# A change to a kernel

A Trainium2 kernel in raw Bass. Each change is traced through the code before it is run; then its result is given, and at the end why.

## The inputs

From the reference program:

~~~python
kernel_name = 'mk_adj_resnorm_d4_adj_r2_1ef789'
~~~

The reference program's inputs, by name, type and shape:

~~~text
x: float32 [4096, 128]
adj: float32 [4096, 4096]
L0_gnn_W1: float32 [128, 128]
L0_gnn_f1: float32 [4096]
L0_gnn_W2: float32 [128, 128]
L0_gnn_f2: float32 [4096]
L1_gnn_weight: float32 [256, 128]
L2_gnn_W_msg: float32 [128, 128]
L2_gnn_b_msg: float32 [128]
L2_gnn_W_q: float32 [128, 128]
L2_gnn_W_k: float32 [128, 128]
L2_gnn_gate_bias: float32 []
L2_gnn_W_upd: float32 [256, 128]
L2_gnn_b_upd: float32 [128]
L2_gnn_ln_gamma: float32 [128]
L2_gnn_ln_beta: float32 [128]
L3_gnn_W: float32 [128, 128]
L3_gnn_b: float32 [128]
~~~

## The kernel

This version passes the check below. Parts that the changes do not touch are left out, as marked.

~~~python
from collections import namedtuple
from contextlib import ExitStack
import concourse.bass as bass
from concourse import mybir
P = 128
N = 4096
F = 128
NB = N // P
CH = 1024
NC = N // CH
CB = CH // P
SJ = 2
STEPS = NB // SJ
LOADS = 5
RING = 4
BANK = 512
HALVES = CH // BANK
HB = CB // HALVES
PASSES = 8
GATED = 6
AHEAD = 4
LONE_LOGITS = 5
A_EXP = 10
G_EXP = 12
Y_EXP = [3, -2, 0, -5, 5, 2, 5, 5]
Q_EXP, K_EXP = -3, 4
LN_EPS = 1e-5
G_RING = 4
ALU = mybir.AluOpType
ACT = mybir.ActivationFunctionType
AX = mybir.AxisListType.X
# ... lines 32 to 34 left out
UP, DOWN = [0, 1, 2, 3], [3, 2, 1, 0]
ORDER = {0: UP, 1: UP, 2: DOWN, 3: UP, 4: DOWN, 5: UP, 6: UP, 7: UP, 8: DOWN}
WHOLE = (1, 7)
HALF = (2, 3, 4, 5, 8)
AHEAD_OF = (1, 2, 3, 4, 7)
LATE = (4,)
SAVED_IN = {(2, 0): 1, (3, 0): 1, (3, 1): 1, (2, 3): 2, (1, 3): 2, (0, 3): 2, (0, 2): 4, (1, 0): 3, (2, 1): 3,
            (3, 2): 3, (1, 2): 4, (0, 1): 4, (3, 3): 3, (2, 2): 3, (1, 1): 2, (0, 0): 4}
SQUARE_SLOTS = 4
BIAS_STEPS = 7
GATED_ORDER = {0: [1, 2, 0, 3], 1: [0, 2, 3, 1], 2: [0, 1, 3, 2], 3: [0, 1, 2, 3]}
PER_CHUNK = {
    "rows": {1: 1, 2: 1, 3: 1, 4: 2, 5: 5, 6: 1, 7: 1, 8: 1},
    "x_T": {4: 1, 5: 1},
    "relu_z": {2: 1},
    "val": {1: 1, 3: 1, 4: 1, 5: 1},
    "nonlin": {6: 1, 7: 1, 8: 1},
    "resid": {6: 1, 8: 1},
    "root": {4: 1, 5: 1, 6: 2, 8: 1},
    "ln": {4: 1, 5: 1, 6: 1, 8: 1},
    "msg": {5: 1},
    "qk": {5: 2},
}
def nth(stage, p, k, run=0):
    per = PER_CHUNK[stage]
    return NC * sum(n for q, n in per.items() if q < p) + per[p] * k + run + 1
OWN, BOTH, TAIL = "own", "own and next, step by step", "own, then next"
GROUP = STEPS // NC
Block = namedtuple("Block", "p k i j mode")
def blocks_of(p):
    o = ORDER[p]
    both, last = (BOTH, TAIL) if p in AHEAD_OF else (OWN, OWN)
    if p == GATED:
        at = [(k, j, OWN) for k in range(NC) for j in GATED_ORDER[k]]
    elif p in WHOLE:
        at = [(0, 0, OWN), (0, 1, OWN), (0, 2, OWN), (1, 1, OWN), (0, 3, OWN), (1, 2, OWN), (1, 3, OWN), (1, 0, both),
              (2, 2, OWN), (2, 3, OWN), (2, 0, both), (2, 1, both), (3, 3, OWN), (3, 0, both), (3, 1, both),
              (3, 2, last)]
    else:
        at = [(1, 1, OWN), (0, 0, OWN), (1, 0, OWN if p in LATE else last), (2, 2, OWN), (2, 0, both), (2, 1, both),
              (3, 3, OWN), (3, 0, both), (3, 1, both), (3, 2, last)]
        if p - 1 in LATE:
            at.insert(3, (2, 3, OWN))
    return [Block(p, k, o[k], o[j], mode) for k, j, mode in at]
Step = namedtuple("Step", "n p k i j0")
Unit = namedtuple("Unit", "step p k use s first last")
def kept_steps(*steps):
    return [(i, (j * GROUP + t) * SJ) for i, j, t in steps]
IN_SQUARES, IN_X_T, IN_ROWS = RING, RING + SQUARE_SLOTS, RING + SQUARE_SLOTS + 2
KEPT = {3: dict(zip(kept_steps((1, 1, 1), (1, 1, 2), (1, 1, 3)), (IN_X_T + 1, IN_ROWS, IN_X_T))),
        7: dict(zip(kept_steps((0, 0, 3), (0, 3, 0), (0, 2, 2), (0, 2, 3), (1, 3, 1), (1, 3, 2)),
                    (IN_SQUARES, IN_SQUARES + 1, IN_SQUARES + 2, IN_SQUARES + 3, IN_X_T, IN_X_T + 1)))}
def plan():
    steps, units, kept = [], [], {}
    for p in range(1, PASSES + 1):
        for b in blocks_of(p):
            group = []
            for t in range(GROUP):
                at = (b.i, (b.j * GROUP + t) * SJ)
                if at in KEPT.get(p - 1, ()):
                    group.append(kept[at])
                    continue
                group.append(Step(len(steps), p, b.k, *at))
                steps.append(group[-1])
                if at in KEPT.get(p, ()):
                    kept[at] = group[-1]
            if p == GATED:
                units += [(st, p, b.k, "own", s) for st in group for s in range(SJ)]
            elif b.mode == BOTH:
# ... lines 104 to 108 left out
    key = [(p, k, use) for _, p, k, use, _ in units]
    first, last = {}, {}
    for n, x in enumerate(key):
        first.setdefault(x, n)
        last[x] = n
    return steps, [Unit(*unit, first[x] == n, last[x] == n) for n, (unit, x) in enumerate(zip(units, key))]
STREAM, UNITS = plan()
FIRST_USE, LAST_USE, LAST_IN_PASS, SUM_DONE = {}, {}, {}, {}
for _n, _u in enumerate(UNITS):
    FIRST_USE.setdefault(_u.step.n, _n)
    LAST_USE[_u.step.n] = _n
    if _u.p == _u.step.p:
        LAST_IN_PASS[_u.step.n] = _n
    SUM_DONE[_u.p, _u.k, _u.use] = _n
SLOT, HALVES_BEFORE, _holds = [], [], {}
for _st in STREAM:
    _kept = KEPT.get(_st.p, {})
    SLOT.append(_kept.get((_st.i, _st.j0), sum(s < RING for s in SLOT) % RING))
    HALVES_BEFORE.append(_holds.get(SLOT[-1]) if SLOT[-1] < RING else None)
    _holds[SLOT[-1]] = _st.n
PLAIN_BEFORE = [sum(st.p != GATED for st in STREAM[:n]) for n in range(len(STREAM) + 1)]
GATED_FROM = PLAIN_BEFORE.index(PLAIN_BEFORE[-1] - sum(st.p > GATED for st in STREAM))
SQUARED = [st.n for st in STREAM if SAVED_IN.get((st.i, st.j0 * P // CH)) == st.p]
SQUARED_BEFORE = [sum(n < m for n in SQUARED) for m in range(len(STREAM) + 1)]
SECOND_USES = [n for n, u in enumerate(UNITS) if u.p != u.step.p]
SAVED = sorted((p, k) for p, k, use in SUM_DONE if use == "next")
LAST_GATED = 10 + GATED
LENGTH = {0: 1, 1: 4, 2: 3, 3: 4, 4: 8, 5: 11, 6: 32, 7: 4, 8: 10, LAST_GATED: 15}
def timing(p, k):
    return LAST_GATED if (p, k) == (GATED, NC - 1) else p
def epilogues():
    out = [(0, k, k) for k in range(NC)]
    for p in range(1, PASSES + 1):
        for k in range(NC):
            q, kk, before = out[-1]
            out.append((p, k, max(SUM_DONE[p, k, "own"] + 1, before + LENGTH[timing(q, kk)])))
    return out[:-1]
EPILOGUES = epilogues()
def epilogue_by_unit():
    at = {}
    for p, k in SAVED:
        at.setdefault(SUM_DONE[p, k, "next"] + 1, []).append((p, k, "save"))
    for p, k, start in EPILOGUES:
        for t in range(LENGTH[timing(p, k)] + 1):
            at.setdefault(start + t, []).append((p, k, t))
    return at
DUE_AT = epilogue_by_unit()
THE_END = max(DUE_AT)
def build(nc, adj, x, xt, W1, f1, W2, f2, Wcat, W_msg, b_msg, W_qT, W_kT, gate_bias, W_upd, b_upd, ln_g,
          ln_b, W3, b3, out):
    with ExitStack() as ctx:
        def sb(name, shape, dt=F32):
            return ctx.enter_context(nc.sbuf_tensor(name, shape, dt))
        def sem(name):
            return ctx.enter_context(nc.semaphore(name))
        a_ring = sb("a_ring", [P, LOADS, SJ, CH])
# ... lines 165 to 170 left out
        squares = sb("squares", [P, SQUARE_SLOTS, SJ * CH])
        qT_hi, qT_lo, kT_hi, kT_lo = [squares[:, t, :].bitcast(F16) for t in range(SQUARE_SLOTS)]
        gates = sb("gates", [P, G_RING, CH])
        z_T = sb("z_T", [P, CH])
        val = sb("val", [P, CB, F])
        tmp = sb("tmp", [P, CB, F])
        tmp_T = tmp[:, :, :].rearrange("p b f -> p (b f)")
# ... lines 178 to 180 left out
        moments = sb("moments", [P, CB, 2])
        stats = sb("stats", [P, 3, CB])
        neg_half = sb("neg_half", [P, CB])
        ident = sb("ident", [P, P])
# ... lines 185 to 188 left out
        f1c, f2c = sb("f1c", [P, NB]), sb("f2c", [P, NB])
        bmsg, gbias = sb("bmsg", [P, 1]), sb("gbias", [P, 1])
        gam, bet = sb("gam", [P, F]), sb("bet", [P, F])
        ones, b3_rows = sb("ones", [P, P], BF16), sb("b3_rows", [P, F], BF16)
# ... lines 193 to 195 left out
        acc = ctx.enter_context(nc.psum_tensor("acc", [P, 2, CH], F32))
        spare = ctx.enter_context(nc.psum_tensor("spare", [P, CH], F32))
        rows = ctx.enter_context(nc.psum_tensor("rows", [P, CB, F], F32))
# ... lines 199 to 210 left out
        s_rows, s_xT = sem("rows_written"), sem("x_T_saved")
        s_zt, s_val, s_nl = sem("z_T_ready"), sem("val_ready"), sem("nonlinearity_done")
        s_res = sem("residual_added")
        s_bn, s_moments, s_var = sem("ln_bn"), sem("ln_moments"), sem("ln_var")
# ... lines 215 to 223 left out
        saved_squares = nc.dram_tensor("saved_squares", (NC, STEPS, P, SJ, CH), F32, kind="Internal").ap()
        small = [(w2[:], W2), (w3[:], W3), (wmsg[:], W_msg), (wqT, W_qT),
                 (wkT, W_kT), (wcat[:, :, :], Wcat.rearrange("(t k) n -> k t n", t=2)),
                 (wupd[:, :, :], W_upd.rearrange("(t k) n -> k t n", t=2)), (f1c[:], f1), (f2c[:], f2),
                 (bmsg[:], b_msg.rearrange("(k a) -> k a", a=1)), (gbias[:], gate_bias.partition_broadcast(P)),
                 (bupd, b_upd.partition_broadcast(P)), (gam[:], ln_g.partition_broadcast(P)),
                 (bet[:], ln_b.partition_broadcast(P)), (b3r, b3.partition_broadcast(P))]
        SMALL = 16 * len(small)
        def blk(t, b):
            return t[:, b * P:(b + 1) * P]
        def over_blocks(v):
            return v[:, :].unsqueeze(1).to_broadcast([P, CB, F])
        def over_features(v):
            return v.unsqueeze(2).to_broadcast([P, CB, F])
        def x_chunk(p, k):
            i = ORDER[p][k]
            return x_rows[:, i * CB:(i + 1) * CB, :]
        def x_T_chunk(p, k):
            i = ORDER[p][k]
            return x_T[:, i * CH:(i + 1) * CH]
        def y_chunk(y, p, k):
            i = ORDER[p][k]
            return y[:, p % 2, i * CH:(i + 1) * CH]
        def flat(v):
            return v.rearrange("p b f -> p (b f)")
        def y_ready(p, j):
            return NC * p + ORDER[p].index(j) + 1
        def epilogue(stages, since, until):
            for n in range(since, until + 1):
                for p, k, t in DUE_AT.get(n, []):
                    for stage in stages.get(timing(p, k), {}).get(t, []):
                        stage(p, k)
            return max(since, until + 1)
        def freed(st):
            return LAST_USE[HALVES_BEFORE[st.n]] + 1 if HALVES_BEFORE[st.n] is not None else 0
        def lead(st):
            n = LAST_IN_PASS[st.n - RING] + 1 if st.n >= RING else 0
            return max(n, FIRST_USE[st.n] - RING) if any(n <= u < FIRST_USE[st.n] for u in SECOND_USES) else n
        def halves_free(eng, st, used):
# ... lines 263 to 265 left out
            elif n >= IN_ROWS:
                eng.wait_ge(s_wqk_product, 1)
                eng.wait_ge(s_bias, 2 * BIAS_STEPS)
            elif n >= IN_X_T and st.p > GATED:
                eng.wait_ge(s_rows, nth("rows", GATED, NC - 1))
            elif IN_SQUARES <= n < IN_X_T and st.p > GATED:
                eng.wait_ge(s_lg, NB * NC)
            elif IN_SQUARES <= n < IN_X_T:
                for t in range(SQUARE_SLOTS):
                    eng.wait_ge(s_stored[t], 16 * len(SQUARED) // SQUARE_SLOTS)
        def loaded(st):
            return a_ring[:, st.n % LOADS, :, :]
# ... lines 278 to 291 left out
        def half(v, h):
            return v[:, h * HB:(h + 1) * HB, :]
        def half_T(v, h):
            return v[:, h * BANK:(h + 1) * BANK]
        def last(stage, n):
            return nth(stage, PASSES, NC - 1) - 1 + n
        def part(i):
            return gates[:, i, :]
        def gated_index(st, s):
            return (st.n - GATED_FROM) * SJ + s
        def square_slot(st):
            return SQUARED_BEFORE[st.n] % SQUARE_SLOTS
        def slot_free(u):
            before = STREAM[GATED_FROM + u // SJ - RING]
            return LAST_USE[before.n] + 1 - (SJ - 1 - u % SJ if before.p == GATED else 0)
        def in_idle_sums(u):
            return u % NB >= LONE_LOGITS and (u - LONE_LOGITS) % 2 == 0
        def logits_of(u):
            return acc[:, (u // NB + 1) % 2, :] if in_idle_sums(u) else spare[:, :]
        def logits_before(u):
            v = u - 1
            while v >= 0 and in_idle_sums(v) != in_idle_sums(u):
                v -= 1
            return v if in_idle_sums(u) is False or v // NB == u // NB else -1
        def takes_over(p, k):
            return (p - 1, NC - 1 - k) in SAVED
        def back(p):
            return 2.0 ** -((G_EXP if p == GATED else A_EXP) + Y_EXP[p - 1])
        def buffers_free(eng, p, k):
            if p == PASSES and k:
                eng.wait_ge(s_ln, nth("ln", p, k - 1))
            elif p == GATED and k:
                eng.wait_ge(s_rows, nth("rows", p, k - 1))
            else:
                eng.wait_ge(s_y, NC * p + k)
            if p in (4, 5) and (p, k) != (4, 0):
                q, kk = (p, k - 1) if k else (p - 1, NC - 1)
                eng.wait_ge(s_xT, nth("x_T", q, kk))
        def low_half_made(eng, n, s):
            if STREAM[n].p == GATED:
                eng.wait_ge(s_glo, gated_index(STREAM[n], s) + 1)
            else:
                eng.wait_ge(s_alo, PLAIN_BEFORE[n] + 1)
        def y_source(p, k):
            if p in (2, 5):
                return flat(rows[:, :, :])
            if p == 7:
                return xn_T
            return flat(val[:, :, :]) if p in (1, 3) else flat(x_chunk(p, k))
        block = ctx.enter_context(nc.Block())
        @block.sync
        def _(sp):
            def load(st):
                if st.n >= LOADS:
                    before = STREAM[st.n - LOADS]
                    if before.p == GATED:
                        sp.wait_ge(s_g, gated_index(before, SJ - 1) + 1)
                    else:
                        sp.wait_ge(s_alo, PLAIN_BEFORE[before.n] + 1)
                        if before.n in SQUARED:
                            sp.wait_ge(s_save, SQUARED_BEFORE[before.n] + 1)
                source = adj
                if st.p == GATED:
                    source = saved_squares
                    if st.n == GATED_FROM:
                        for t in range(SQUARE_SLOTS):
                            sp.wait_ge(s_stored[t], 16 * len(SQUARED) // SQUARE_SLOTS)
                sp.dma_start(loaded(st), source[st.i, st.j0 // SJ]).then_inc(s_a[st.n % LOADS], 16)
                if st.n >= LOADS and before.n in SQUARED:
                    sp.dma_start(saved_squares[before.i, before.j0 // SJ],
                                 squares[:, square_slot(before), :].rearrange("p (s c) -> p s c", s=SJ)
                                 ).then_inc(s_stored[square_slot(before)], 16)
            for ic in range(NC):
                sp.dma_start(x_chunk(0, ic), x[:, ic * CB:(ic + 1) * CB, :]).then_inc(s_x[ic], 16)
                load(STREAM[ic])
            for st in STREAM[NC:]:
                load(st)
            for h in range(HALVES):
                sp.wait_ge(s_ln, last("ln", h + 1))
                first = ORDER[PASSES][NC - 1] * CB + h * HB
                sp.dma_start(out[:, first:first + HB, :], x_rows[:, first:first + HB, :]).then_inc(s_last_out, 16)
            sp.wait_ge(s_out, 16 * (NC - 1))
            sp.wait_ge(s_last_out, 16 * HALVES)
        @block.tensor
        def _(pe):
            def transposes(source):
                for b in range(CB):
                    last = pe.transpose(rows[:, b, :], source(b), ident[:, :])
                last.then_inc(s_rows, 1)
            def by_node(*terms, blocks=range(CB), begins=True):
                for b in blocks:
                    for t, (left, right) in enumerate(terms):
                        last = pe.matmul(rows[:, b, :], blk(left, b), right, start=(begins and t == 0),
                                         stop=(t == len(terms) - 1 and (begins or b % HB == HB - 1)))
                last.then_inc(s_rows, 1)
            def bias(row, halves=range(HALVES)):
                pe.wait_ge(s_bias, 2 * BIAS_STEPS)
                for h in halves:
                    pe.matmul(half(rows, h), ones[:, :], row[:, :].unsqueeze(1).to_broadcast([P, HB, F]), start=True,
                              stop=False)
            def by_feature(weight, right):
                for h in range(HALVES):
                    last = pe.matmul(flat(rows[:, :, :])[:, h * BANK:(h + 1) * BANK], weight,
                                     right[:, h * BANK:(h + 1) * BANK], start=True, stop=True)
                last.then_inc(s_rows, 1)
            def project(p, k):
                if p == 2:
                    pe.wait_ge(s_zrelu, nth("relu_z", p, k))
# ... lines 400 to 417 left out
                else:
                    bias(b3_rows)
                    by_node((z_T, w3[:, :]), begins=False)
            def x_transposes(p, k):
                pe.wait_ge(s_ln, nth("ln", p, k))
                transposes(lambda b: x_chunk(p, k)[:, b, :])
            def messages(p, k):
                pe.wait_ge(s_xT, nth("x_T", p, k))
                by_feature(wmsg[:], x_T_chunk(p, k))
            def query_key_weights(p, k):
                if k == 0:
                    pe.wait_ge(s_small, SMALL)
                    pe.matmul(spare[:, :F], wqT, wkT, start=True, stop=True).then_inc(s_wqk_product, 1)
            def queries(p, k):
                pe.wait_ge(s_msg, nth("msg", p, k))
                by_feature(w_qk[:], tmp_T)
            def message_rows(p, k):
                pe.wait_ge(s_qk, nth("qk", p, k, 1))
                transposes(lambda b: blk(tmp_T, b))
            stages = {
                1: {2: [project, query_key_weights]},
                2: {2: [project]},
                3: {2: [project]},
                4: {2: [project], 8: [x_transposes]},
                5: {2: [project], 6: [x_transposes], 7: [messages], 8: [queries], 10: [message_rows]},
                6: {3: [project]},
                7: {1: [project]},
                8: {3: [project]},
                LAST_GATED: {2: [project]},
            }
            at = 0
            def blocks_in(unit):
                return range(SJ) if unit.s is None else [unit.s]
            def high_products(unit, halves=range(HALVES)):
                st = unit.step
                y_pass = unit.p - 1 if unit.use == "own" else unit.p
                sums = acc[:, unit.k % 2, :] if unit.use == "own" else spare[:, :]
                for s in blocks_in(unit):
                    begins = unit.first and s == (unit.s or 0)
                    for y in (y_hi, y_lo):
                        for h in halves:
                            mm = pe.matmul(sums[:, h * BANK:(h + 1) * BANK], blk(y[:, y_pass % 2, :], st.j0 + s),
                                           slot(a_hi, st)[:, s, h * BANK:(h + 1) * BANK],
                                           start=(begins and y is y_hi), stop=False)
                return mm
            def low_products(unit, halves=range(HALVES)):
                st = unit.step
                y_pass = unit.p - 1 if unit.use == "own" else unit.p
                sums = acc[:, unit.k % 2, :] if unit.use == "own" else spare[:, :]
                for s in blocks_in(unit):
                    for h in halves:
                        mm = pe.matmul(sums[:, h * BANK:(h + 1) * BANK], blk(y_hi[:, y_pass % 2, :], st.j0 + s),
                                       slot(a_lo, st)[:, s, h * BANK:(h + 1) * BANK],
                                       start=False, stop=(unit.last and s == SJ - 1))
                return mm
            def logit(u):
# ... lines 474 to 478 left out
                if u % NB == LONE_LOGITS:
                    pe.wait_ge(s_zt, NC * (GATED - 1) + st.k)
                if j % CB == 0 and st.k == 0:
                    pe.wait_ge(s_qk, nth("qk", 5, ORDER[5].index(j // CB), 1 if u == 0 else 0))
                if u % NB == 0 and st.k:
                    pe.wait_ge(s_qk, nth("qk", 5, ORDER[5].index(st.i), 1))
                for t, (k, q) in enumerate([(kT_hi, qT_hi), (kT_hi, qT_lo), (kT_lo, qT_hi)]):
                    for h in range(HALVES):
                        mm = pe.matmul(logits_of(u)[:, h * BANK:(h + 1) * BANK], blk(k, j),
# ... lines 488 to 490 left out
            for n, unit in enumerate(UNITS[:-GROUP]):
# ... lines 492 to 494 left out
                st = unit.step
                if st.p == GATED:
                    pe.wait_ge(s_ghi, gated_index(st, unit.s) + 1)
                elif FIRST_USE[st.n] == n:
# ... lines 499 to 507 left out
                high_products(unit).then_inc(s_hi_used, 1)
                if st.p == GATED:
                    pe.wait_ge(s_glo, gated_index(st, unit.s) + 1)
                elif FIRST_USE[st.n] == n:
# ... lines 512 to 514 left out
            def half_step(t, h):
                unit = UNITS[t - GROUP]
                if h == 0:
                    pe.wait_ge(s_ahi, PLAIN_BEFORE[unit.step.n] + 1)
                high_products(unit, [h])
                if h == 0:
                    pe.wait_ge(s_alo, PLAIN_BEFORE[unit.step.n] + 1)
                return low_products(unit, [h])
            def project_half(h):
                pe.wait_ge(s_zt, NC * PASSES - 1 + h + 1)
                bias(b3_rows, [h])
                by_node((z_T, w3[:, :]), blocks=range(h * HB, (h + 1) * HB), begins=False)
# ... lines 527 to 534 left out
        def _(act):
            act.dma_start(w1[:], W1).then_inc(s_w1, 16)
            def evacuate(p, k):
                if not takes_over(p, k):
                    act.wait_ge(s_unit, SUM_DONE[p, k, "own"] + 1)
                    buffers_free(act, p, k)
                    act.activation(z_T[:, :], acc[:, k % 2, :], ACT.Copy, scale=back(p)).then_inc(s_zt, 1)
            def save_sums(p, k):
                i = ORDER[p][k]
                act.wait_ge(s_unit, SUM_DONE[p, k, "next"] + 1)
                act.wait_ge(s_zt, NC * (p - 1) + k + 1)
                act.activation(part(i), spare[:, :], ACT.Copy, scale=back(p + 1)).then_inc(s_saved, 1)
            def relu_z(p, k):
                act.wait_ge(s_zt, NC * (p - 1) + k + 1)
                act.activation(z_T[:, :], z_T[:, :], ACT.Relu).then_inc(s_zrelu, 1)
            def y_high(p, k):
                if p == 0:
                    act.wait_ge(s_x[k], 16)
                elif p in (2, 5):
                    act.wait_ge(s_rows, nth("rows", p, k, PER_CHUNK["rows"][p] - 1))
                elif p == 7:
                    act.wait_ge(s_nl, nth("nonlin", p, k))
                elif p in (1, 3):
                    act.wait_ge(s_val, nth("val", p, k))
                else:
                    act.wait_ge(s_ln, nth("ln", p, k, PER_CHUNK["ln"][p] - 1))
                act.activation(y_chunk(y_hi, p, k), y_source(p, k), ACT.Copy, scale=2.0 ** Y_EXP[p]).then_inc(s_yhi, 1)
            def save_x_T(p, k):
                act.wait_ge(s_rows, nth("rows", p, k, 1))
                act.activation(x_T_chunk(p, k), flat(rows[:, :, :]), ACT.Copy).then_inc(s_xT, 1)
            def save_m_T(p, k):
                act.wait_ge(s_rows, nth("rows", p, k, 2))
                act.activation(tmp_T, flat(rows[:, :, :]), ACT.Identity, bias=bmsg[:, 0:1]).then_inc(s_msg, 1)
            def save_w_qk(p, k):
                if k == 0:
                    act.wait_ge(s_wqk_product, 1)
                    act.activation(w_qk[:], spare[:, :F], ACT.Copy).then_inc(s_wqk, 1)
            def qk_high(run, dst, exp):
                def go(p, k):
                    i = ORDER[p][k]
                    if k == 0 and not run:
                        for t in range(SQUARE_SLOTS):
                            act.wait_ge(s_stored[t], 16 * len(SQUARED) // SQUARE_SLOTS)
                    if run:
                        act.wait_ge(s_rows, nth("rows", p, k, 3))
                    else:
                        act.wait_ge(s_msg, nth("msg", p, k))
                    act.activation(dst[:, i * CH:(i + 1) * CH], flat(rows[:, :, :]) if run else tmp_T, ACT.Copy,
                                   scale=2.0 ** exp).then_inc(s_qkhi, 1)
                return go
            def relu(p, k):
                act.wait_ge(s_rows, nth("rows", p, k))
                act.activation(val[:, :, :], rows[:, :, :], ACT.Relu).then_inc(s_nl, 1)
            def normalise_first(blocks):
                def go(p, k):
                    act.wait_ge(s_shift, 2 * k + 1)
                    for b in blocks:
                        op = act.activation(xn[:, b, :], val[:, b, :], ACT.Identity, bias=stats[:, 2, b:b + 1],
                                            scale=stats[:, 1, b:b + 1])
                    if blocks[-1] % HB == HB - 1:
                        op.then_inc(s_first, 1)
                return go
            def normalise_again(blocks):
                def go(p, k):
                    act.wait_ge(s_shift, min(2 * k + 2, 2 * NC - 1))
                    for b in blocks:
                        op = act.activation(x_chunk(p, k)[:, b, :], val[:, b, :], ACT.Identity,
                                            bias=stats[:, 2, b:b + 1], scale=stats[:, 1, b:b + 1])
                    if b == CB - 1:
                        op.then_inc(s_ln, 1)
                return go
            def silu(p, k):
                act.wait_ge(s_rows, nth("rows", p, k))
                act.activation(xn_T, flat(rows[:, :, :]), ACT.Silu).then_inc(s_nl, 1)
            stages = {
                0: {0: [y_high]},
                1: {0: [evacuate], 1: [save_w_qk], 2: [y_high]},
                2: {0: [evacuate, relu_z], 2: [y_high]},
                3: {0: [evacuate], 3: [y_high]},
                4: {0: [evacuate], 6: [y_high], 8: [save_x_T]},
                5: {0: [evacuate], 6: [save_x_T], 7: [save_m_T], 8: [qk_high(0, kT_hi, K_EXP)],
                    9: [qk_high(1, qT_hi, Q_EXP)], 10: [y_high]},
                6: {1: [evacuate], 5: [relu], 13: [normalise_first([0, 1])], 14: [normalise_first([2, 3])],
                    15: [normalise_first([4, 5])], 16: [normalise_first([6, 7])], 26: [normalise_again([0, 1])],
                    27: [normalise_again([2, 3])], 28: [normalise_again([4, 5])], 29: [normalise_again([6, 7])],
                    30: [y_high]},
                7: {0: [evacuate], 2: [silu], 3: [y_high]},
                8: {0: [evacuate], 3: [silu]},
                LAST_GATED: {0: [evacuate], 4: [relu], 12: [normalise_again(range(CB))], 15: [y_high]},
            }
            for p in AHEAD_OF:
                stages[p]["save"] = [save_sums]
            at = 0
            def split_high(st):
                act.wait_ge(s_a[st.n % LOADS], 16 * (st.n // LOADS + 1))
                halves_free(act, st, s_hi_used)
                if HALVES_BEFORE[st.n] is not None:
                    low_half_made(act, HALVES_BEFORE[st.n], SJ - 1)
                act.activation(slot(a_hi, st), loaded(st), ACT.Copy, scale=2.0 ** A_EXP).then_inc(s_ahi, 1)
                if st.n in SQUARED:
                    n = SQUARED_BEFORE[st.n]
                    if n >= SQUARE_SLOTS:
                        act.wait_ge(s_stored[square_slot(st)], 16 * (n // SQUARE_SLOTS))
                    act.activation(squares[:, square_slot(st), :].rearrange("p (s c) -> p s c", s=SJ), loaded(st),
                                   ACT.Square).then_inc(s_save, 1)
            def gate_high(u):
                st = STREAM[GATED_FROM + u // SJ]
                act.wait_ge(s_g, u + 1)
                act.wait_ge(s_hi_used, slot_free(u))
                low_half_made(act, st.n - RING, u % SJ)
                act.activation(slot(a_hi, st)[:, u % SJ, :], gates[:, u % G_RING, :], ACT.Copy).then_inc(s_ghi, 1)
            for st in STREAM:
                if st.p != GATED:
                    at = epilogue(stages, at, lead(st))
                    split_high(st)
                    continue
                for s in range(SJ):
# ... lines 652 to 656 left out
                    elif u == 0:
                        act.wait_ge(s_zt, NC * (GATED - 1) - 1)
                    act.activation(gates[:, u % G_RING, :], logits_of(u), ACT.Sigmoid, bias=gbias[:, 0:1],
                                   scale=2.0 ** -(Q_EXP + K_EXP) * F ** -0.5).then_inc(s_pr, 1)
                    if u >= 1:
                        gate_high(u - 1)
# ... lines 663 to 665 left out
            for h in range(HALVES):
# ... lines 667 to 669 left out
                act.activation(half_T(z_T, h), half_T(acc[:, (NC - 1) % 2, :], h), ACT.Copy,
                               scale=back(PASSES)).then_inc(s_zt, 1)
                act.wait_ge(s_rows, last("rows", h + 1))
                act.activation(half_T(xn_T, h), half_T(flat(rows[:, :, :]), h), ACT.Silu).then_inc(s_nl, 1)
        @block.vector
        def _(dve):
            def take_over(p, k):
                if takes_over(p, k):
                    i = ORDER[p][k]
                    dve.wait_ge(s_unit, SUM_DONE[p, k, "own"] + 1)
                    buffers_free(dve, p, k)
                    dve.wait_ge(s_saved, SAVED.index((p - 1, ORDER[p - 1].index(i))) + 1)
                    dve.scalar_tensor_tensor(out=z_T[:, :], in0=acc[:, k % 2, :], scalar=back(p), in1=part(i),
                                             op0=ALU.mult, op1=ALU.add).then_inc(s_zt, 1)
            def y_low(p, k):
                dve.wait_ge(s_yhi, NC * p + k + 1)
                dve.scalar_tensor_tensor(out=y_chunk(y_lo, p, k), in0=y_source(p, k), scalar=2.0 ** Y_EXP[p],
                                         in1=y_chunk(y_hi, p, k), op0=ALU.mult, op1=ALU.subtract).then_inc(s_y, 1)
            def values(p, k):
                i = ORDER[p][k]
                dve.wait_ge(s_rows, nth("rows", p, k))
                if p == 1 and k == 0:
                    dve.wait_ge(s_small, SMALL)
                if p in (1, 3):
                    right, op = over_features((f1c if p == 1 else f2c)[:, i * CB:(i + 1) * CB]), ALU.mult
                else:
                    right, op = x_chunk(p, k), ALU.add
                dve.tensor_tensor(val[:, :, :], rows[:, :, :], right, op).then_inc(s_val, 1)
            def split_bias(src, dst, done):
                def after(n):
                    dve.wait_ge(s_bias, done + n)
# ... lines 701 to 711 left out
            def split_biases(p, k):
                if k == 0:
                    dve.wait_ge(s_small, SMALL)
                    dve.wait_ge(s_rows, nth("rows", 1, NC - 1))
                    dve.memset(bupd_rows, 0.0).then_inc(s_zeroed, 1)
                    dve.wait_ge(s_zeroed, 3)
                    split_bias(bupd, bupd_rows, 0)
                    split_bias(b3r, b3_rows, BIAS_STEPS)
            def residual(p, k):
                dve.wait_ge(s_nl, nth("nonlin", p, k))
                dve.tensor_tensor(val[:, :, :], xn[:, :, :], x_chunk(p, k), ALU.add).then_inc(s_res, 1)
            def block_stats(blocks):
                for b in blocks:
                    dve.bn_stats(bn[:, b, :], val[:, b, :]).then_inc(s_bn, 1)
            def join_stats(blocks, before):
                dve.wait_ge(s_bn, before + len(blocks))
                for b in blocks:
                    dve.bn_aggr(moments[:, b, :], bn[:, b, :]).then_inc(s_moments, 1)
                dve.wait_ge(s_moments, before + len(blocks))
                first, end = blocks[0], blocks[-1] + 1
                dve.tensor_scalar(stats[:, 0, first:end], moments[:, first:end, 1], LN_EPS, None,
                                  ALU.add).then_inc(s_var, 1)
            def moments_of(blocks, before):
                block_stats(blocks)
                join_stats(blocks, before)
            def some_stats(ready, stage, blocks):
                def go(p, k):
                    dve.wait_ge(ready, nth(stage, p, k))
                    block_stats(blocks)
                return go
            def all_stats(run):
                def go(p, k):
                    join_stats(range(CB), CB * (nth("root", p, k, run) - 1))
                return go
            def gamma_half(h):
                def go(p, k):
                    dve.wait_ge(s_first, HALVES * k + h + 1)
                    dve.tensor_tensor(half(xn, h), half(xn, h), gam[:, :].unsqueeze(1).to_broadcast([P, HB, F]),
                                      ALU.mult).then_inc(s_scaled, 1)
                return go
            def residual_half(h):
                def go(p, k):
                    dve.wait_ge(s_xb, k + 1)
                    dve.wait_ge(s_scaled, HALVES * k + h + 1)
                    op = dve.tensor_tensor(half(val, h), half(xn, h), half(x_chunk(p, k), h), ALU.add)
                    if h == HALVES - 1:
                        op.then_inc(s_res, 1)
                return go
            def ln_moments(run, ready, stage):
                def go(p, k):
                    dve.wait_ge(ready, nth(stage, p, k))
                    moments_of(range(CB), CB * (nth("root", p, k, run) - 1))
                return go
            def normalise_blocks(blocks, dst, n):
                dve.wait_ge(s_root, n)
                for b in blocks:
                    op = dve.tensor_scalar(dst(b), val[:, b, :], moments[:, b, 0:1], stats[:, 1, b:b + 1], ALU.subtract,
                                           ALU.mult)
                op.then_inc(s_ln, 1)
            def normalise(p, k):
                normalise_blocks(range(CB), lambda b: x_chunk(p, k)[:, b, :], nth("root", p, k))
            def add_beta(p, k):
                dve.wait_ge(s_rows, nth("rows", p, k, 1))
                dve.tensor_tensor(x_chunk(p, k), x_chunk(p, k), over_blocks(bet), ALU.add).then_inc(s_xb, 1)
            def times_gamma(p, k):
                for b in range(CB):
                    dve.scalar_tensor_tensor(out=xn[:, b, :], in0=val[:, b, :], scalar=moments[:, b, 0:1], in1=gam[:, :],
                                             op0=ALU.subtract, op1=ALU.mult).then_inc(s_scaled, 1)
            def affine_residual(p, k):
                dve.wait_ge(s_root, nth("root", p, k, 0))
                dve.wait_ge(s_xb, k + 1)
                for b in range(CB):
                    dve.wait_ge(s_scaled, HALVES * (NC - 1) + b + 1)
                    op = dve.scalar_tensor_tensor(out=val[:, b, :], in0=xn[:, b, :], scalar=stats[:, 1, b:b + 1],
                                                  in1=x_chunk(p, k)[:, b, :], op0=ALU.mult, op1=ALU.add)
                op.then_inc(s_res, 1)
            def shift(run):
                def go(p, k):
                    dve.wait_ge(s_root, nth("root", p, k, run))
                    dve.scalar_tensor_tensor(out=stats[:, 2, :], in0=moments[:, :, 0], scalar=-1.0, in1=stats[:, 1, :],
                                             op0=ALU.mult, op1=ALU.mult).then_inc(s_shift, 1)
                return go
            def qk_low(run, hi, lo, exp):
                def go(p, k):
                    i = ORDER[p][k]
                    dve.wait_ge(s_qkhi, nth("qk", p, k, run))
                    dve.scalar_tensor_tensor(out=lo[:, i * CH:(i + 1) * CH],
                                             in0=flat(rows[:, :, :]) if run else tmp_T, scalar=2.0 ** exp,
                                             in1=hi[:, i * CH:(i + 1) * CH], op0=ALU.mult,
                                             op1=ALU.subtract).then_inc(s_qk, 1)
                return go
            stages = {
                0: {0: [y_low]},
                1: {0: [take_over], 1: [values], 2: [y_low]},
                2: {0: [take_over], 2: [y_low, split_biases]},
                3: {0: [take_over], 2: [values], 3: [y_low]},
                4: {0: [take_over], 2: [values, ln_moments(0, s_val, "val"), normalise], 6: [y_low]},
                5: {0: [take_over], 2: [values], 3: [ln_moments(0, s_val, "val"), normalise],
                    8: [qk_low(0, kT_hi, kT_lo, K_EXP)], 9: [qk_low(1, qT_hi, qT_lo, Q_EXP)], 10: [y_low, add_beta]},
                6: {6: [some_stats(s_nl, "nonlin", [0, 1])], 7: [some_stats(s_nl, "nonlin", [2, 3])],
                    8: [some_stats(s_nl, "nonlin", [4, 5])], 9: [some_stats(s_nl, "nonlin", [6, 7]), all_stats(0)],
                    11: [shift(0)], 16: [gamma_half(0)], 17: [residual_half(0)], 18: [gamma_half(1)],
                    19: [residual_half(1)], 20: [some_stats(s_res, "resid", [0, 1, 2, 3])],
                    21: [some_stats(s_res, "resid", [4, 5, 6, 7])], 22: [all_stats(1)], 24: [shift(1)], 31: [y_low]},
                7: {3: [y_low]},
                8: {0: [take_over], 5: [residual], 6: [ln_moments(0, s_res, "resid")], 7: [normalise]},
                LAST_GATED: {5: [ln_moments(0, s_nl, "nonlin")], 6: [times_gamma], 7: [affine_residual],
                    9: [ln_moments(1, s_res, "resid")], 11: [shift(1)], 15: [y_low]},
            }
            at = 0
            def split_low(st):
                dve.wait_ge(s_ahi, PLAIN_BEFORE[st.n] + 1)
                halves_free(dve, st, s_unit)
                dve.scalar_tensor_tensor(out=slot(a_lo, st), in0=loaded(st), scalar=2.0 ** A_EXP, in1=slot(a_hi, st),
                                         op0=ALU.mult, op1=ALU.subtract).then_inc(s_alo, 1)
            def gate_low(u):
                st = STREAM[GATED_FROM + u // SJ]
                dve.wait_ge(s_ghi, u + 1)
                dve.wait_ge(s_unit, slot_free(u))
                dve.tensor_tensor(slot(a_lo, st)[:, u % SJ, :], gates[:, u % G_RING, :], slot(a_hi, st)[:, u % SJ, :],
                                  ALU.subtract).then_inc(s_glo, 1)
            for st in STREAM:
                if st.p != GATED:
                    at = epilogue(stages, at, lead(st))
                    split_low(st)
                    continue
                for s in range(SJ):
                    u = gated_index(st, s)
                    at = epilogue(stages, at, FIRST_USE[st.n] + s - AHEAD + 1)
                    dve.wait_ge(s_pr, u + 1)
                    dve.wait_ge(s_a[st.n % LOADS], 16 * (st.n // LOADS + 1))
                    dve.scalar_tensor_tensor(out=gates[:, u % G_RING, :], in0=gates[:, u % G_RING, :],
                                             scalar=2.0 ** G_EXP, in1=loaded(st)[:, s, :], op0=ALU.mult,
                                             op1=ALU.mult).then_inc(s_g, 1)
                    if u >= 1:
                        gate_low(u - 1)
                    if u == NB * NC - 1:
                        gate_low(u)
            epilogue(stages, at, THE_END)
            def moments_half(h):
                dve.wait_ge(s_nl, last("nonlin", h + 1))
                dve.tensor_tensor(half(val, h), half(xn, h), half(x_chunk(PASSES, NC - 1), h),
                                  ALU.add).then_inc(s_res, 1)
                dve.wait_ge(s_res, last("resid", h + 1))
                moments_of(range(h * HB, (h + 1) * HB), CB * last("root", 0) + h * HB)
            def normalise_half(h):
                first = ORDER[PASSES][NC - 1] * CB
                normalise_blocks(range(h * HB, (h + 1) * HB), lambda b: x_rows[:, first + b, :], last("root", h + 1))
            moments_half(0)
            normalise_half(0)
            moments_half(1)
            normalise_half(1)
        @block.gpsimd
        def _(pool):
            pool.memset(ident[:, :], 0.0).then_inc(s_id0, 1)
            pool.wait_ge(s_id0, 1)
            pool.affine_select(out=ident[:, :], in_=ident[:, :], compare_op=ALU.not_equal, fill=1.0, base=0,
                               pattern=[[-1, P]], channel_multiplier=1).then_inc(s_id, 1)
            pool.memset(ones[:, :], 1.0).then_inc(s_zeroed, 1)
            pool.memset(b3_rows[:, :], 0.0).then_inc(s_zeroed, 1)
            pool.memset(neg_half[:, :], -0.5).then_inc(s_exponent, 1)
            def root_of(blocks, n):
                first, end = blocks[0], blocks[-1] + 1
                pool.wait_ge(s_var, n)
                pool.tensor_tensor(stats[:, 1, first:end], stats[:, 0, first:end], neg_half[:, first:end],
                                   ALU.pow).then_inc(s_root, 1)
            def root(run):
                def go(p, k):
                    if p > GATED or (p == GATED and (run or k)):
                        pool.wait_ge(s_ln, NC * (p - 4) + k if p == GATED else NC * 3)
                    root_of(range(CB), nth("root", p, k, run))
                return go
            def store(p, k):
                i = ORDER[p][k]
                pool.wait_ge(s_ln, nth("ln", p, k))
                pool.dma_start(out[:, i * CB:(i + 1) * CB, :], x_chunk(p, k)).then_inc(s_out, 16)
            stages = {4: {2: [root(0)]}, 5: {3: [root(0)]}, 6: {9: [root(0)], 22: [root(1)]}, 8: {6: [root(0)], 7: [store]},
                      LAST_GATED: {5: [root(0)], 9: [root(1)]}}
            at = 0
            pool.wait_ge(s_alo, RING)
            for dst, src in small:
                pool.dma_start(dst, src).then_inc(s_small, 16)
            pool.wait_ge(s_exponent, 1)
            epilogue(stages, at, THE_END)
            for h in range(HALVES):
                root_of(range(h * HB, (h + 1) * HB), last("root", h + 1))
def kernel(**inputs):
    import numpy as np
    import concourse.bacc as bacc
    from concourse.bass_utils import run_bass_kernel_spmd
    def columns(v):
        return np.ascontiguousarray(v.reshape(NB, P).T)
    adj = np.asarray(inputs["adj"])
    x = np.asarray(inputs["x"])
    laid_out = {
        "adj": np.ascontiguousarray(adj.reshape(NC, CH, STEPS, SJ, P).transpose(0, 2, 4, 3, 1)),
        "x": np.ascontiguousarray(x.reshape(NB, P, F).transpose(1, 0, 2)),
        "xt": np.ascontiguousarray(x.T),
        "W1": np.asarray(inputs["L0_gnn_W1"]), "f1": columns(np.asarray(inputs["L0_gnn_f1"])),
        "W2": np.asarray(inputs["L0_gnn_W2"]), "f2": columns(np.asarray(inputs["L0_gnn_f2"])),
        "Wcat": np.asarray(inputs["L1_gnn_weight"]),
        "W_msg": np.asarray(inputs["L2_gnn_W_msg"]), "b_msg": np.asarray(inputs["L2_gnn_b_msg"]),
        "W_qT": np.ascontiguousarray(np.asarray(inputs["L2_gnn_W_q"]).T),
        "W_kT": np.ascontiguousarray(np.asarray(inputs["L2_gnn_W_k"]).T),
# ... lines 916 to 922 left out
    for name, a in laid_out.items():
        arrays[f"{name}_dram"] = a
        args[name] = nc.dram_tensor(f"{name}_dram", a.shape, mybir.dt.from_np(a.dtype), kind="ExternalInput").ap()
    args["out"] = nc.dram_tensor("out_dram", (P, NB, F), F32, kind="ExternalOutput").ap()
# ... lines 927 to 930 left out
~~~

## The check

Each version is built for the chip and then run in the instruction-level simulator with its race detector on. The run must end, and the outputs must be finite and agree with the reference within bounds. A version can fail by a data race, a semaphore race, a deadlock, NaN or inf, wrong values, a read of memory that it has not written, or a refusal by the build. The simulator fills memory that was never written with NaN and refuses most reads of bytes that still belong to an earlier tile.

## Change 1, to the kernel above

~~~diff
--- before.py
+++ after.py
@@ -70,6 +70,10 @@
         at = [(0, 0, OWN), (0, 1, OWN), (0, 2, OWN), (1, 1, OWN), (0, 3, OWN), (1, 2, OWN), (1, 3, OWN), (1, 0, both),
               (2, 2, OWN), (2, 3, OWN), (2, 0, both), (2, 1, both), (3, 3, OWN), (3, 0, both), (3, 1, both),
               (3, 2, last)]
+        if p == 1:
+            at = [(0, 0, OWN), (0, 1, OWN), (0, 2, OWN), (0, 3, OWN), (1, 1, OWN), (1, 2, OWN), (1, 0, both),
+                  (1, 3, OWN), (2, 0, both), (2, 2, OWN), (2, 3, OWN), (2, 1, both), (3, 3, OWN), (3, 0, both),
+                  (3, 1, both), (3, 2, last)]
     else:
         at = [(1, 1, OWN), (0, 0, OWN), (1, 0, OWN if p in LATE else last), (2, 2, OWN), (2, 0, both), (2, 1, both),
               (3, 3, OWN), (3, 0, both), (3, 1, both), (3, 2, last)]
@@ -132,10 +136,10 @@
 SQUARED_BEFORE = [sum(n < m for n in SQUARED) for m in range(len(STREAM) + 1)]
 SECOND_USES = [n for n, u in enumerate(UNITS) if u.p != u.step.p]
 SAVED = sorted((p, k) for p, k, use in SUM_DONE if use == "next")
-LAST_GATED = 10 + GATED
-LENGTH = {0: 1, 1: 4, 2: 3, 3: 4, 4: 8, 5: 11, 6: 32, 7: 4, 8: 10, LAST_GATED: 15}
+LAST_GATED, LAST_FIFTH = 10 + GATED, 15
+LENGTH = {0: 1, 1: 4, 2: 3, 3: 4, 4: 8, 5: 11, 6: 32, 7: 4, 8: 10, LAST_GATED: 15, LAST_FIFTH: 17}
 def timing(p, k):
-    return LAST_GATED if (p, k) == (GATED, NC - 1) else p
+    return {(GATED, NC - 1): LAST_GATED, (5, NC - 1): LAST_FIFTH}.get((p, k), p)
 def epilogues():
     out = [(0, k, k) for k in range(NC)]
     for p in range(1, PASSES + 1):
@@ -444,6 +448,7 @@
                 7: {1: [project]},
                 8: {3: [project]},
                 LAST_GATED: {2: [project]},
+                LAST_FIFTH: {2: [project], 9: [x_transposes], 11: [messages], 13: [queries], 16: [message_rows]},
             }
             at = 0
             def blocks_in(unit):
@@ -582,6 +587,9 @@
                     act.activation(dst[:, i * CH:(i + 1) * CH], flat(rows[:, :, :]) if run else tmp_T, ACT.Copy,
                                    scale=2.0 ** exp).then_inc(s_qkhi, 1)
                 return go
+            def sigmoid_table(p, k):
+                if k == 2:
+                    act.activation(stats[:, 2, 0:1], gbias[:, 0:1], ACT.Sigmoid)
             def relu(p, k):
                 act.wait_ge(s_rows, nth("rows", p, k))
                 act.activation(val[:, :, :], rows[:, :, :], ACT.Relu).then_inc(s_nl, 1)
@@ -613,7 +621,7 @@
                 3: {0: [evacuate], 3: [y_high]},
                 4: {0: [evacuate], 6: [y_high], 8: [save_x_T]},
                 5: {0: [evacuate], 6: [save_x_T], 7: [save_m_T], 8: [qk_high(0, kT_hi, K_EXP)],
-                    9: [qk_high(1, qT_hi, Q_EXP)], 10: [y_high]},
+                    9: [qk_high(1, qT_hi, Q_EXP)], 10: [y_high, sigmoid_table]},
                 6: {1: [evacuate], 5: [relu], 13: [normalise_first([0, 1])], 14: [normalise_first([2, 3])],
                     15: [normalise_first([4, 5])], 16: [normalise_first([6, 7])], 26: [normalise_again([0, 1])],
                     27: [normalise_again([2, 3])], 28: [normalise_again([4, 5])], 29: [normalise_again([6, 7])],
@@ -621,6 +629,8 @@
                 7: {0: [evacuate], 2: [silu], 3: [y_high]},
                 8: {0: [evacuate], 3: [silu]},
                 LAST_GATED: {0: [evacuate], 4: [relu], 12: [normalise_again(range(CB))], 15: [y_high]},
+                LAST_FIFTH: {1: [evacuate], 10: [save_x_T], 12: [save_m_T], 13: [qk_high(0, kT_hi, K_EXP)],
+                    14: [qk_high(1, qT_hi, Q_EXP)], 17: [y_high]},
             }
             for p in AHEAD_OF:
                 stages[p]["save"] = [save_sums]
@@ -817,6 +827,9 @@
                 8: {0: [take_over], 5: [residual], 6: [ln_moments(0, s_res, "resid")], 7: [normalise]},
                 LAST_GATED: {5: [ln_moments(0, s_nl, "nonlin")], 6: [times_gamma], 7: [affine_residual],
                     9: [ln_moments(1, s_res, "resid")], 11: [shift(1)], 15: [y_low]},
+                LAST_FIFTH: {3: [values], 4: [some_stats(s_val, "val", [0, 1, 2, 3])],
+                    5: [some_stats(s_val, "val", [4, 5, 6, 7]), all_stats(0)], 7: [normalise],
+                    14: [qk_low(0, kT_hi, kT_lo, K_EXP)], 15: [qk_low(1, qT_hi, qT_lo, Q_EXP)], 17: [y_low, add_beta]},
             }
             at = 0
             def split_low(st):
@@ -858,8 +871,8 @@
                 first = ORDER[PASSES][NC - 1] * CB
                 normalise_blocks(range(h * HB, (h + 1) * HB), lambda b: x_rows[:, first + b, :], last("root", h + 1))
             moments_half(0)
+            moments_half(1)
             normalise_half(0)
-            moments_half(1)
             normalise_half(1)
         @block.gpsimd
         def _(pool):
@@ -886,7 +899,7 @@
                 pool.wait_ge(s_ln, nth("ln", p, k))
                 pool.dma_start(out[:, i * CB:(i + 1) * CB, :], x_chunk(p, k)).then_inc(s_out, 16)
             stages = {4: {2: [root(0)]}, 5: {3: [root(0)]}, 6: {9: [root(0)], 22: [root(1)]}, 8: {6: [root(0)], 7: [store]},
-                      LAST_GATED: {5: [root(0)], 9: [root(1)]}}
+                      LAST_GATED: {5: [root(0)], 9: [root(1)]}, LAST_FIFTH: {5: [root(0)]}}
             at = 0
             pool.wait_ge(s_alo, RING)
             for dst, src in small:
~~~

### Trace

1. Hunks in order.
 - `blocks_of`: a new block order for p == 1. It moves units, SUM_DONE, EPILOGUES and the use of `acc` and `spare`.
 - `timing`/`LENGTH`: the last chunk of pass 5 gets its own key, 15, with length 17.
 - PE stages: a LAST_FIFTH row.
 - ACT: `sigmoid_table` writes `stats[:, 2, 0:1]` and reads `gbias`; it is added at stage 10 of pass 5; a LAST_FIFTH row.
 - DVE: a LAST_FIFTH row.
 - DVE tail: `moments_half(1)` now comes before `normalise_half(0)`.
 - Pool: a LAST_FIFTH row with `root(0)`.

2. Block order, coverage. ORDER[1] is UP, so o[k] = k. The new list for k=0 is j 0,1,2,3; for k=1 it is 1,2,0,3; for k=2 it is 0,2,3,1; for k=3 it is 3,0,1,2. All 16 blocks appear once. Modes: (1,0), (2,0), (2,1), (3,0), (3,1) are BOTH and (3,2) is `last`, which is TAIL because 1 is in AHEAD_OF. These are the same second-use blocks as before, so SAVED keeps (1,1), (1,2), (1,3).

3. Unit numbers. GROUP = STEPS // NC = 16 // 4 = 4 steps per block. KEPT has only keys 3 and 7, so pass 1 drops no step. The unit-building lines for BOTH are left out (part of `plan`), but the mode is named "own and next, step by step" and units are appended block by block. So:
 - k=0, four blocks: units 0 to 15.
 - (1,1): 16 to 19. (1,2): 20 to 23.
 - (1,0,both): 4 own and 4 next, 24 to 31.
 - (1,3): 32 to 35.
 - (2,0,both): 36 to 43, and so on.

4. Does y of pass 1, chunk 0 exist before its second use? SUM_DONE[1,0,own] = 15, so its epilogue starts at max(16, 3+1) = 16. `y_low` is due at stage 2, point 18. The first next unit is about 25. Previously the start was 20 and the first next unit about 29, so the distance is unchanged and the order of work is sound.

5. Does `query_key_weights` collide with the next sums in `spare`? It is at stage 2 of (1,0), point 18, and ACT `save_w_qk` is at point 17. The first next unit is still seven points after it, as in the old order. The wait that guards `spare` there lies in left-out PE lines; nothing printed weakens it.

6. The end of chunk k=1. The own sum of k=1 covers (1,1), (1,2), (1,0), (1,3), so SUM_DONE[1,1,"own"] = 35. The next sum of k=1 is only block (1,0), so SUM_DONE[1,1,"next"] is at most 31. In the old list (1,0,both) was the last k=1 block (units 28 to 35), so own and next ended together. The order of the two ends has now been reversed. Does an epilogue depend on it?

7. `epilogue_by_unit` puts the save at `SUM_DONE[p, k, "next"] + 1` = 32. The main epilogue of (1,1) starts at max(36, 16 + 4) = 36, and ACT's `evacuate` is its stage 0, point 36. `epilogue` walks `for n in range(since, until + 1)` in ascending order, so ACT issues `save_sums(1, 1)` before `evacuate(1, 1)`, whatever `lead` does to the placement of splits.

8. `save_sums` waits `act.wait_ge(s_unit, SUM_DONE[p, k, "next"] + 1)` and then `act.wait_ge(s_zt, NC * (p - 1) + k + 1)`. For p=1, k=1 the second is s_zt >= 0 + 1 + 1 = 2.

9. Who raises s_zt? Printed increments are `evacuate` on ACT, `take_over` on DVE, and the final-half activation on ACT. `take_over` acts only if `takes_over(p, k)`, that is (p-1, 3-k) in SAVED; for p=1 this asks for (0, ...), and `plan` starts at p=1, so no such key exists. In pass 1 every increment is thus an `evacuate` on ACT. `evacuate(1,0)` at point 16 makes s_zt 1. The second increment is `evacuate(1,1)` at point 36, behind the save in ACT's own stream.

10. Can ACT pass the wait? It is an instruction on ACT's own sequence; the sequencer reads instructions in order, and the Trainium skill gives ScalarE a strict FIFO, so `evacuate(1,1)` cannot run ahead of it. s_zt stays at 1 and the wait asks for 2. ACT blocks for ever. PE then runs out of `a_hi` splits, DVE stops on s_ahi, and SP stops on s_alo.

11. Could the wait be reached differently, if BOTH placed its next units later than step 3 has them? They belong to block (1,0), whose iteration of `for b in blocks_of(p)` precedes that of (1,3), and the mode describes pairing per step. The printed code has no carry of next units from one block to a later one. For k=2 and k=3 the last own block also ends the next sum ((2,1,both) and (3,2,last)), so only k=1 is trapped.

12. Squares. SQUARED, SQUARED_BEFORE and `square_slot` are computed from STREAM; (2,0) comes earlier, with (3,0) and (3,1) later. A store of step m goes out with load m+5, which depends on nothing later than m. This closes.

13. LAST_FIFTH. `takes_over(5,3)` needs (4,0) in SAVED, and k=0 has no next blocks, so `evacuate` on ACT is the right one and leaving out `take_over` on DVE is harmless. The order runs: evacuate 1, project 2, values 3, statistics 4 and 5, root 5, normalise 7, x_transposes 9, save_x_T 10, messages 11, save_m_T 12, queries 13, qk_high 13/14, qk_low 14/15, message_rows 16, y_high and y_low 17. `some_stats` makes 8 s_bn increments, and `all_stats(0)` waits for the same total as `moments_of` did. The counts agree.

14. `sigmoid_table`. `gbias` comes from the small loads; DVE waits s_small in `values(1,0)` and ACT waits s_val after that, so the bytes are written. `stats[:, 2, :]` is next written by `shift` in pass 6, after DVE has waited s_nl from a later ACT `relu`. Operands are in SBUF and `gbias` is [P, 1]; legal.

15. Tail swap. `moments_half(1)` uses blocks 4 to 7 of val, moments and stats; `normalise_half(0)` uses blocks 0 to 3 behind its own `s_root` wait. ACT raises s_nl for half 1 without waiting for half 0's s_ln in the printed lines, and Pool's roots wait s_var in half order. This closes, with some unseen lines around 667 to 669.

16. Weighing. The self-wait in steps 7 to 10 happens on every schedule, early in pass 1, before any of the other changed parts is reached. The forecast is a hang: ACT waits for s_zt = 2, which only its own later `evacuate(1, 1)` would provide.

Verdict before the run: it deadlocks (chance of passing: 4 in 100).

### Result

The version deadlocked.

~~~text
DeadlockException: Deadlock detected!
simulate(): machine quiescent with 39 timeline(s) still parked — deadlock:
  core 0 I-12337: parked on SemWait { wait: SyncWait { sync_type: semaphore, id: 113, ant_name: Some("a_hi_ready"), wait_mode: sem_ge_imm, wait_value: Some(32), wait_reg: None }, receive_overhead_ns: 11 }
  core 0 I-124: parked on SemWait { wait: SyncWait { sync_type: semaphore, id: 114, ant_name: Some("a_lo_ready"), wait_mode: sem_ge_imm, wait_value: Some(32), wait_reg: None }, receive_overhead_ns: 0 }
  core 0 I-1470: parked on SemWait { wait: SyncWait { sync_type: semaphore, id: 113, ant_name: Some("a_hi_ready"), wait_mode: sem_ge_imm, wait_value: Some(32), wait_reg: None }, receive_overhead_ns: 29 }
  core 0 I-14809: parked on SemWait { wait: SyncWait { sync_type: semaphore, id: 135, ant_name: Some("ln_var"), wait_mode: sem_ge_imm, wait_value: Some(1), wait_reg: None }, receive_overhead_ns: 35 }
[cut]
~~~

## Trying a fix

Steps 6 to 10 found it. Split 32 is step 31, whose `lead` is 32, where `save_sums(1, 1)` is due; hence "a_hi_ready" and "a_lo_ready" park at 32. Pass 1 has no `take_over`, so its first writes to `part(i)` need no `s_zt`; passes that reuse parts keep that wait.

~~~diff
--- before.py
+++ after.py
@@ -548,5 +548,6 @@
                 i = ORDER[p][k]
                 act.wait_ge(s_unit, SUM_DONE[p, k, "next"] + 1)
-                act.wait_ge(s_zt, NC * (p - 1) + k + 1)
+                if p > 1:
+                    act.wait_ge(s_zt, NC * (p - 1) + k + 1)
                 act.activation(part(i), spare[:, :], ACT.Copy, scale=back(p + 1)).then_inc(s_saved, 1)
             def relu_z(p, k):
~~~

The save at point 32 then needs only finished units, so ACT reaches split 32 and the own sum of chunk 1 can end at unit 35. The next sums of chunk 2 start near unit 37, after the save is issued. The new block order is kept. The remaining risk is a left-out tensor wait on `spare`, or a race in the fifth-pass row or the tail, which the early stop hid; the printed counts there agree. Chance of passing: 84 in 100.

The patched version passed the check.

The run confirms that pass 1's saves need no count on `s_zt` and that the new block order, the fifth-pass row and the tail swap pass together; no hunk was tested alone, and the patched version was not run on a chip. The patch cures the fault and gives up no part of the change. That split 32 has `lead` 32 assumes the left-out pairing of BOTH units.

## Why change 1 failed

An engine that runs its instructions in order must not wait for a count that only its own later instruction supplies. The rule comes from the code and from the Trainium skill, which makes ScalarE strictly FIFO. Before the change, `(1, 0, both)` ended k=1, so with the step-by-step pairing that `BOTH` names, whose lines are left out, `evacuate(1, 1)` at 35 came before the save at 36. A chip would hang too.

The trace in hindsight. The forecast was right, and steps 6 to 10 decided it. Steps 3 and 11 rested on the left-out unit lines of `plan`; the parked waits agree with them. The parked waits on `a_hi_ready` and `a_lo_ready` also support step 10's chain. No wait on `z_T_ready`, the semaphore on which ACT would be parked, is among the printed messages; the patch, which only drops that wait in pass 1 and then passes, bears it out. The closings in steps 12 to 15 concern the new order, the LAST_FIFTH rows, `sigmoid_table` and the tail swap, all still present in the patched version; its pass supports them in the simulator. Step 5's guard on `spare` and part of step 15 lean on left-out lines.

To carry over. When a change reorders blocks whose end points schedule stages on one in-order engine, recompute each stage's point and check that any stage waiting for a count that cannot be reached without an increment from the same engine still comes after the instruction that makes that increment. Where it does not, ask whether the wait protects anything in that pass.
